# A change to a kernel

A Trainium2 kernel in raw Bass. Each change is traced through the code before it is run; then its result is given, and at the end why.

## The inputs

From the reference program:

~~~python
kernel_name = 'mk_gnn_ffn_d2_gnn_r16_6e0166'
~~~

The reference program's inputs, by name, type and shape:

~~~text
x: float32 [6250, 256]
src: int32 [100000]
dst: int32 [100000]
edge_attr_64: float32 [100000, 64]
edge_weight: float32 [100000]
L0_gnn_w_self: float32 [256, 256]
L0_gnn_w_neigh: float32 [256, 256]
L0_ffn_sW1: float32 [256, 256]
L0_ffn_sb1: float32 [256]
L0_ffn_sW2: float32 [256, 128]
L0_ffn_sb2: float32 [128]
L0_ffn_sW3: float32 [128, 256]
L0_ffn_sb3: float32 [256]
L0_ffn_eW1: float32 [4, 256, 128]
L0_ffn_eb1: float32 [4, 128]
L0_ffn_eW2: float32 [4, 128, 64]
L0_ffn_eb2: float32 [4, 64]
L0_ffn_eW3: float32 [4, 64, 256]
L0_ffn_eb3: float32 [4, 256]
L0_ffn_gW: float32 [256, 4]
L0_ffn_gb: float32 [4]
L1_gnn_u: float32 [64, 128]
L1_gnn_W1: float32 [448, 512]
L1_gnn_b1: float32 [512]
L1_gnn_W2: float32 [512, 256]
L1_gnn_b2: float32 [256]
L1_ffn_Wg: float32 [8, 256]
L1_ffn_bg: float32 [8]
L1_ffn_W1: float32 [8, 1024, 256]
L1_ffn_b1: float32 [8, 1024]
L1_ffn_W2: float32 [8, 256, 1024]
L1_ffn_b2: float32 [8, 256]
~~~

## The kernel

This version passes the check below. Parts that the changes do not touch are left out, as marked.

~~~python
import concourse.bass as bass
from concourse import mybir
from contextlib import ExitStack
import itertools
import math
P = 128
D = 256
N = 6250
NT = -(-N // P)
NP = NT * P
G = 7
NG = NT // G
E = 100000
RUN = 4
# ... lines 15 to 19 left out
SLOTS = 7
ITS = RUNS // SLOTS
assert ITS * SLOTS == RUNS
# ... lines 23 to 28 left out
assert QC * QJ == NC
# ... lines 30 to 39 left out
assert NI_A % 8 == 0 and FIRST % 8 == 0 and UNTIL % 8 == 0
assert RUNS + NT - 1 <= NI_A <= NI4
# ... lines 42 to 46 left out
assert ITS4 * STEP4 + HALF4 == NL and max(ITEMS4) <= IJ * P
assert COUNT_ITS * SLOTS + 1 == NT + 1
assert COUNT_ITS * SLOTS + NT + 1 - SLOTS <= FIRST
NRANK = RANKS * (UNTIL - FIRST) // 8
assert NRANK >= NT + 1
EA = 64
ER = EA + 2
RING = 8
assert NC + P <= 2 * 512
NX = 8
HX = 1024
# ... lines 58 to 67 stand in the diff
ARENA = 27160
LN_EPS = 1e-5
f32 = mybir.dt.float32
i32 = mybir.dt.int32
bf16 = mybir.dt.bfloat16
ALU = mybir.AluOpType
ACT = mybir.ActivationFunctionType
AX = mybir.AxisListType
ds = bass.ds
class Room:
    def __init__(self, whole, at, end):
        self.whole, self.at, self.end = whole, at, end
    def take(self, shape, dt):
        n = math.prod(shape[1:])
        assert self.at + n <= self.end, (shape, self.at, self.end)
# ... lines 83 to 90 left out
    def __init__(self, engine, sem, base=0):
        self.engine, self.sem, self.base, self.n = engine, sem, base, 0
# ... lines 93 to 101 left out
assert sum(CHAINS, ()) == tuple(range(G))
XN_PARTS = (range(0, 4), range(4, G))
assert NB % 5 == 0
# ... lines 105 to 112 left out
assert QUARTERS == 4 and QUARTERS * SC * NG == NC and 4 * SC // EACH == 28
assert NC % (2 * SC) == 0 and SC % EACH == 0 and 2 * SC % (TURNS * EACH) == 0
def build(nc, a, out):
# ... lines 116 to 120 left out
    def sem(name):
        return ctx.enter_context(nc.semaphore(name))
    def dram(name, shape, dt=f32):
        return nc.dram_tensor(name, shape, dt, kind="Internal").ap()
    with ctx:
        xn_d = dram("xn_rows", [NP, D])
        edges_d = dram("sorted_edges", [EP, ER])
        item_d = dram("item_rows", [2, NL], i32)
        xd_d = dram("dispatched", [NX * CAP + SPARE * P, ED])
        degrees_d = dram("degrees_moved", [NB, P])
        hx_d = dram("hidden_parts", [NG * P, 4 * G * P])
        psum = ctx.enter_context(nc.psum_tensor("psum", [P, 8, 512], f32))
        ident = sb("ident", [P, P])
# ... lines 134 to 145 left out
        pos_i = sb("pos_i", [P, NC], i32, early)
        front = sb("front", [P, 5 * NC], f32, early)
        stage = front[:, 0:2 * SC * ER].rearrange("p (h c f) -> p h c f", h=2, c=SC)
        assert 2 * SC * ER <= 5 * NC
        s_att = [sem(f"attributes_loaded{h}") for h in range(2)]
        s_sca = [sem(f"scattered{turn}") for turn in range(TURNS)]
        s_const = sem("constants")
# ... lines 153 to 175 left out
        def alone(engine):
            engine.sem_inc(s_turn, 1)
# ... lines 178 to 204 left out
        if True:
            it_src = sb("it_src", [P, NC], i32, ph)
            dst_c = sb("dst_c", [P, NC], f32, ph)
            w_c = sb("w_c", [P, NC], f32, ph)
            rows = sb("rows", [P, SLOTS * RUN, D], f32, ph)
# ... lines 210 to 212 left out
            raw_i = shared[0:QC, 3 * QJ * P:5 * QJ * P].bitcast(i32).rearrange("p (n j e) -> p n j e", n=2, j=QJ)
            idx = sb("idx", [P, SLOTS * RUN], i32, ph)
            tile_b0 = sb("tile_b0", [P, NI4 + AHEAD], f32, ph)
            row_i = sb("row_i", [1, 4, NI4 + AHEAD], i32, ph)
            row4_i = sb("row4_i", [1, 2, NL], i32, ph)
            iota_i = sb("iota_i", [P, P], i32, ph)
            dst_i = front[:, 0 * NC:1 * NC].bitcast(i32)
            src_i = front[:, 1 * NC:2 * NC].bitcast(i32)
# ... lines 221 to 226 left out
            thr_i = sb("thr_i", [P, NB + 2], i32, ph)
            item_i = sb("item_i", [P, IJ], i32, ph)
# ... lines 229 to 232 left out
            st_i = sb("st_i", [P, NB + 1], i32, ph)
            up_i = sb("up_i", [P, NB + 1], i32, ph)
            c0_i = sb("c0_i", [P, NB + 1], i32, ph)
            c1_i = sb("c1_i", [P, NB + 1], i32, ph)
# ... lines 237 to 245 left out
            sev_i = sb("sev_i", [P, IJ], i32, ph)
            sev_q = sb("sev_q", [P, IJ], i32, ph)
            base = sb("base", [P, len(SEGMENTS), NRANK], f32, ph)
            bnum = sb("bnum", [P, NRANK], f32, ph)
            bnum_i = sb("bnum_i", [P, NRANK], i32, ph)
# ... lines 251 to 253 left out
            zero = sb("zero", [P, ED], f32, ph)
# ... lines 255 to 271 left out
            with nc.Block() as block:
# ... lines 273 to 295 left out
                def _(pool):
# ... lines 297 to 321 left out
                    def gathers(it, first):
                        for u in range(SLOTS):
# ... lines 324 to 330 left out
                            for c in range(u * RUN, (u + 1) * RUN):
                                pool.indirect_dma_start(
                                    out=rows[:, c, :], out_offset=None, in_=xn_d,
                                    in_offset=bass.IndirectOffsetOnAxis(ap=idx[:, c:c + 1], axis=0)).then_inc(s_gat[u], 16)
# ... lines 335 to 340 left out
                    for c in range(BEGUN):
# ... lines 342 to 344 left out
                        pool.indirect_dma_start(
                            out=edges_d, out_offset=bass.IndirectOffsetOnAxis(ap=pos_i[:, c:c + 1], axis=0),
                            in_=stage[:, 0, c, :], in_offset=None).then_inc(s_sca[batch % TURNS], 16)
                @block.scalar
                def _(act):
                    act.wait_ge(s_own, 2)
                    act.wait_ge(s_const, 7)
                    act.dma_start(xd_d[NX * CAP:NX * CAP + SPARE * P, :].rearrange("(r p) d -> p r d", p=P),
                                  zero[:, :].unsqueeze(1).to_broadcast([P, SPARE, ED])).then_inc(s_xdz, 16)
                    act.dma_start(out["y"][NP:NP + P, :], zero[:, 0:D]).then_inc(s_xdz, 16)
                    def deviation(g):
                        act.wait_ge(s_var, g + 1)
                        nc.scalar.activation(sd[:, :], mv[:, :, 1], ACT.Sqrt, bias=eps[:, :]).then_inc(s_sd, 1)
                    def normalised(g):
# ... lines 359 to 361 left out
                        for k in XN_PARTS[0]:
                            t = g * G + k
                            nc.scalar.activation(xn_st[:, k, :], xr[:, t, :], ACT.Identity,
                                                 bias=nmr[:, t:t + 1], scale=rstd[:, t:t + 1]).then_inc(s_xn[0], 1)
# ... lines 366 to 371 left out
                    def indices(part, first):
                        c0, c1 = IDX_PARTS[part] * RUN, IDX_PARTS[part + 1] * RUN
                        nc.scalar.activation(idx[:, c0:c1], it_src[:, ds(first + c0, c1 - c0)], ACT.Copy).then_inc(s_idx, 1)
# ... lines 375 to 381 left out
                    def source_count(b):
                        act.wait_ge(s_const, 1)
# ... lines 384 to 391 left out
                    def weigh(it, u):
                        act.wait_ge(s_const, 1)
# ... lines 394 to 413 left out
                def _(dve):
# ... lines 415 to 418 left out
                    dve.wait_ge(s_const, 11)
# ... lines 420 to 435 left out
                    def columns(n, to):
                        for h, (j0, j1) in enumerate(COL_PARTS):
                            dve.wait_ge(s_et, 2 * n + h + 1)
                            here = psum[:, 2 * n + h, 0:(j1 - j0) * QC]
                            if n == 0:
                                last = nc.vector.tensor_scalar(to[:, j0 * QC:j1 * QC], here, float(NP - 1), None, ALU.min)
                            else:
                                last = nc.vector.tensor_copy(to[:, j0 * QC:j1 * QC], here)
                            last.then_inc(s_ec, 1)
# ... lines 445 to 594 left out
                    with dve.Fori(FIRST // RING, UNTIL // RING) as it:
                        def ranks(r):
# ... lines 597 to 606 left out
                            nc.vector.copy_predicated(pos[:, :], mask.bitcast(i32), rank[:, :]).then_inc(s_rank, 1)
# ... lines 608 to 619 left out
                def _(pe):
                    pe.sem_inc(s_mm, RING)
                    pe.wait_ge(s_const, 11)
                    def columns(n):
                        for h, (j0, j1) in enumerate(COL_PARTS):
                            for j in range(j0, j1):
                                last = nc.tensor.transpose(psum[:, 2 * n + h, (j - j0) * QC:(j - j0 + 1) * QC], raw_f[:, n, j, :], ident[0:QC, 0:QC])
                            last.then_inc(s_et, 1)
# ... lines 628 to 686 left out
        flat = acc[:, :, :].rearrange("p b d -> p (b d)")
# ... lines 688 to 690 left out
        if True:
# ... lines 692 to 727 left out
            def columns(c):
                return slice(CHAINS[c][0] * P, (CHAINS[c][-1] + 1) * P)
# ... lines 730 to 744 left out
            fw2 = sb("fw2", [P, NX, HX // P, D], f32, weights)
            fb1 = sb("fb1", [P, NX, HX // P], f32, weights)
# ... lines 747 to 820 left out
            with nc.Block() as block:
# ... lines 822 to 872 left out
                def _(pool):
# ... lines 874 to 884 left out
                    for c in range(BEGUN, NC):
# ... lines 886 to 892 left out
                        pool.indirect_dma_start(
                            out=edges_d, out_offset=bass.IndirectOffsetOnAxis(ap=pos_i[:, c:c + 1], axis=0),
                            in_=stage[:, q % 2, c % SC, :], in_offset=None).then_inc(s_sca[turn], 16)
# ... lines 896 to 904 left out
                def _(act):
                    act.wait_ge(s_w3, 16 * 18)
                    act.wait_ge(s_c3, 7)
                    def xn_rows(c, g):
# ... lines 909 to 911 left out
                        for k in CHAINS[c]:
                            t = g * G + k
                            nc.scalar.activation(xs[:, k, :], xr[:, t, :], ACT.Identity,
                                                 bias=nmr[:, t:t + 1], scale=rstd[:, t:t + 1]).then_inc(s_xs, 1)
# ... lines 916 to 923 left out
                    def deviation3(c, g):
                        act.wait_ge(s_v3, nth(c, g) + 1)
                        nc.scalar.activation(ln["sd"][:, span(c)], ln["mv"][:, span(c), 1], ACT.Sqrt, bias=eps[:, :]).then_inc(s_sd3, 1)
                    def ffn_rows(c, g):
# ... lines 928 to 930 left out
                        for k in CHAINS[c]:
                            last = nc.scalar.activation(yr[:, k, :], xr[:, g * G + k, :], ACT.Identity,
                                                        bias=ln["nmr"][:, k:k + 1], scale=ln["rstd"][:, k:k + 1])
                        last.then_inc(s_y, 1)
                    def ffn(c, g):
# ... lines 936 to 940 left out
                        for m in range(6):
# ... lines 942 to 945 left out
                            nc.scalar.activation(h1[:, m, columns(c)], psum[:, 4 * c + m % 3, 0:w], ACT.Relu, bias=b1[:, m:m + 1]).then_inc(s_h1c, 1)
                        for m in range(3):
                            act.wait_ge(s_h2, nth(c, g) * 3 + m + 1)
                            nc.scalar.activation(h2[:, m, columns(c)], psum[:, 4 * c + m, 0:w], ACT.Relu, bias=b2[:, m:m + 1]).then_inc(s_h2c, 1)
                    def deviation4(c, g):
                        act.wait_ge(s_v6, nth(c, g) + 1)
                        nc.scalar.activation(ln["sd"][:, span(c)], ln["mv"][:, span(c), 1], ACT.Sqrt, bias=eps[:, :]).then_inc(s_sd6, 1)
                    def first_rows(c, g):
                        act.wait_ge(s_ln6, nth(c, g) + 1)
                        act.wait_ge(s_t2, 2 * nth(c, g) + 2)
                        for k in CHAINS[c]:
                            last = nc.scalar.activation(yr[:, k, :], xr[:, g * G + k, :], ACT.Identity,
                                                        bias=ln["nmr"][:, k:k + 1], scale=ln["rstd"][:, k:k + 1])
                        last.then_inc(s_a5, 1)
                    def part_out(c, g):
                        w = len(CHAINS[c]) * P
                        for m in range(4):
                            act.wait_ge(s_h5, nth(c, g) * 4 + m + 1)
                            nc.scalar.activation(h1[:, m, columns(c)], psum[:, 4 * c + m % 2, 0:w], ACT.Copy).then_inc(s_hc5, 1)
                        act.wait_ge(s_hc5, nth(c, g) * 4 + 4)
                        act.dma_start(hx_d[g * P:(g + 1) * P, :].rearrange("p (m n) -> p m n", m=4)[:, :, columns(c)],
                                      h1[:, 0:4, columns(c)]).then_inc(s_hxo[c], 16)
# ... lines 968 to 1000 left out
                    act.dma_start(tile_bi[:, :], item_d[0:1, :].partition_broadcast(P).squeeze(1)).then_inc(s_rst, 16)
# ... lines 1002 to 1025 left out
                def _(pe):
                    pe.wait_ge(s_w3, 16 * 18)
                    pe.wait_ge(s_c3, 7)
                    def gnn(c, g):
                        n = len(CHAINS[c])
                        def transposes(i):
# ... lines 1032 to 1035 left out
                            for j in range(4):
                                rows = xs[:, k, j * P:(j + 1) * P] if j < 2 else acc[:, g * G + k, (j - 2) * P:(j - 1) * P]
# ... lines 1038 to 1060 left out
                    def ffn(c, g):
# ... lines 1062 to 1095 left out
                        for q in range(2):
                            pe.wait_ge(s_h2c, nth(c, g) * 3 + q + 1)
                            nc.tensor.matmul(psum[:, b + q, 0:w], pair[:, q, :], cfT[0:4, columns(c)], start=True, stop=True).then_inc(s_gbr, 1)
# ... lines 1099 to 1106 left out
                    def part(c, g):
                        w, b = len(CHAINS[c]) * P, 4 * c
                        pe.wait_ge(s_a5, nth(c, g) + 1)
                        turn(c, 0, s_t5)
                        pe.wait_ge(s_tc5, 2 * nth(c, g) + 2)
                        for m in range(4):
                            if m >= 2:
                                pe.wait_ge(s_hc5, nth(c, g) * 4 + m - 1)
                            for j in range(2):
                                last = nc.tensor.matmul(psum[:, b + m % 2, 0:w], gw1[:, j, m, :], yT[:, j, columns(c)], start=j == 0, stop=j == 1)
                            last.then_inc(s_h5, 1)
                    for g in range(NG + 1):
# ... lines 1119 to 1126 left out
                        if g:
                            part(1, g - 1)
# ... lines 1129 to 1137 left out
                    with pe.Fori(0, ITS4) as it:
# ... lines 1139 to 1143 left out
                    nc.tensor.transpose(psum[:, HALF4, 0:NB], degrees[:, :], ident[0:NB, 0:NB]).then_inc(s_deg, 1)
                @block.vector
                def _(dve):
# ... lines 1147 to 1197 left out
                    def gates(c, g):
# ... lines 1199 to 1216 left out
                        nc.vector.tensor_copy(cfT[:, columns(c)], psum[0:5, 4 * c + 3, 0:w]).then_inc(s_cTc, 1)
                        for q in range(2):
                            dve.wait_ge(s_gbr, nth(c, g) * 2 + q + 1)
                            dve.wait_ge(s_h2c, nth(c, g) * 3 + q + 2)
                            here = h2[:, 1 + q, columns(c)]
# ... lines 1222 to 1276 left out
                    def onehots(it, u):
                        dve.wait_ge(s_row4[u], it * 16 + 16)
                        dve.wait_ge(s_prd, STEP4 - RING + it * STEP4 + u + 1)
                        nc.vector.scalar_tensor_tensor(
                            hot4[:, u % RING, :, :], iota4.unsqueeze(1).to_broadcast([P, RUN, P]), tile_b[:, ds(it * STEP4 + u, 1)],
                            rows4[:, u, :, EA + 1:EA + 2].bitcast(i32).to_broadcast([P, RUN, P]), ALU.add, ALU.is_equal).then_inc(s_one, 1)
                    for u in range(HALF4):
                        onehots(0, u)
                    def add(it, u, tile):
                        dve.wait_ge(s_prd, STEP4 + it * STEP4 + u + 1)
                        dve.wait_ge(s_add, RING + it * STEP4 + u)
                        there = aggT[:, ds(tile, 1), :].squeeze(1)
                        nc.vector.tensor_tensor(there, there, psum[0:EA + 1, bank4(u), 0:P], ALU.add).then_inc(s_add, 1)
                    def tiles_of(first):
                        return nc.values_load_multi_w_load_instructions(
                            items4[0:1, ds(first, HALF4)], [mybir.EngineType.DVE], min_val=0, max_val=NB - 1,
                            skip_runtime_bounds_check_because="a tile's number is a count of at most NB - 1 buckets")[1]
                    with dve.Fori(0, ITS4) as it:
# ... lines 1295 to 1318 left out
        if True:
            def part(whole, first, *shape):
                n = math.prod(shape)
                names = "abc"[:len(shape)]
                return whole[:, first:first + n].rearrange(f"p ({' '.join(names)}) -> p {' '.join(names)}",
                                                           **dict(zip(names[1:], shape[1:])))
            flat = sums[:, :, :].rearrange("p b n -> p (b n)")
            fb2 = part(flat, 0, NX, D)
            zero8 = flat[:, NX * D:NX * D + ED]
            ge8 = part(flat[0:1, :], NX * D + ED, NTAB, NX)
            after = itertools.accumulate([NX * D + ED + NTAB * NX, NTAB, NTAB, NTAB, NTAB] + [NX] * 6 + [2 * (NX + 1), NX + 1, NX, 2 * NX]
                                         + [2 * (NX + 1)] * 2 + [4 * (NX + 1)])
            off_f, row_b = part(flat[0:1, :], next(after), NTAB), part(flat[0:1, :], next(after), NTAB)
            etab, rtab = part(flat[0:1, :], next(after), NTAB).bitcast(i32), part(flat[0:1, :], next(after), NTAB).bitcast(i32)
            part_f, pad_f, nb_f = part(flat, next(after), NX), part(flat, next(after), NX), part(flat, next(after), NX)
            pad_i, nb_i, nb_s = (part(flat, first, NX).bitcast(i32) for first in itertools.islice(after, 3))
            end8, used8 = part(flat, next(after), 2, NX + 1), part(flat, next(after), NX + 1)
            more8, jump8 = part(flat, next(after), NX), part(flat, next(after), 2, NX)
            early, meta = part(flat, next(after), 2, 1 + NX), part(flat, next(after), 2, 1 + NX)
# ... lines 1338 to 1346 stand in the diff
            wide_xT = xr[:, 0:2, :]
            wide_hT = xr[:, 2:2 + HX // P, :]
            wide_w = xr[:, 6 + HX // P:6 + HX // P + 4 * HX // D, :].rearrange("p (u c m) d -> p u c (m d)", u=2, c=2)
            wide_y = xr[:, 2 + HX // P:6 + HX // P, :].rearrange("p (u h) d -> p u h d", u=2)
            s_in = [sem(f"block_loaded{u}") for u in range(2)]
            s_wn = [sem(f"block_weights_loaded{u}") for u in range(2)]
# ... lines 1353 to 1361 stand in the diff
            s_yb = sem("block_rows")
            s_meta = sem("block_tokens_copied")
            s_yw = sem("block_rows_weighted")
            s_yo = sem("block_summed")
            M = HX // P
            TURNED = NWIDE + 1
            LOADED = (NWIDE + 2) // 2 * 32
            HALF_M = M // 2 * NWIDE
            ADDED = 2 * NWIDE
            NARROW = NWIDE + 2
            LAST = NX * CAP + (SPARE - 1) * P
# ... lines 1373 to 1384 left out
            with nc.Block() as block:
                @block.sync
                def _(sp):
                    def second_weights(e):
                        sp.dma_start(fw2[:, e, :, :], a["f_W2"][e].rearrange("(m p) n -> p m n", p=P)).then_inc(s_w7, 16)
# ... lines 1390 to 1397 left out
                    with nc.allow_non_contiguous_dma(reason="the experts' biases by hidden unit"):
                        sp.dma_start(fb1[:, :, :], a["f_b1"].rearrange("e (m p) -> p e m", p=P)).then_inc(s_w7, 16)
# ... lines 1400 to 1402 left out
                    sp.dma_start(fb2, a["f_b2"].partition_broadcast(P)).then_inc(s_w7, 16)
# ... lines 1404 to 1406 left out
                    def expert(j):
                        return sp.value_load(etab[0:1, ds(j, 1)], min_val=0, max_val=NX - 1)
                    def weights_of(e, u, signal):
                        sp.dma_start(wide_w[:, u, :, :], a["f_W1"][ds(e, 1), :, :].squeeze(0).rearrange("(c p) n -> p c n", p=P)).then_inc(signal, 16)
                    def load_wide(j, u):
                        first = sp.value_load(rtab[0:1, ds(j, 1)], min_val=0, max_val=LAST - P)
                        sp.dma_start(wide_x[:, u, :, :], xd_d[ds(first, W), :].rearrange("(p h) d -> p h d", h=2)).then_inc(s_in[u], 16)
                    for u in range(2):
                        weights_of(expert(u), u, s_in[u])
# ... lines 1416 to 1418 left out
                    with sp.Fori(0, NWIDE // 2 - 1) as it:
                        for u in range(2):
                            j = it * 2 + u + 2
                            e = expert(j)
                            sp.wait_ge(s_xc, j)
                            load_wide(j, u)
                            weights_of(e, u, s_in[u])
                    sp.wait_ge(s_pad, 16 * NX)
                    def load_narrow(j, u):
                        first = sp.value_load(rtab[0:1, ds(j + NARROW, 1)], min_val=0, max_val=LAST)
                        sp.dma_start(xb[:, u, :], xd_d[ds(first, P), :]).then_inc(s_in[u], 16)
                    for u in range(2):
                        sp.wait_ge(s_in[u], 16 * NWIDE)
                        sp.sem_inc(s_in[u], 32)
                        load_narrow(u, u)
# ... lines 1434 to 1451 stand in the diff
                    pool.iota(run_i[:, :], pattern=[[CAP, NX]], base=-1, channel_multiplier=0).then_inc(s_c5, 1)
                    pool.iota(token[:, :], pattern=[[P, NT]], base=0, channel_multiplier=1).then_inc(s_c5, 1)
                    pool.iota(off_i[:, 0:NWIDE + 2], pattern=[[W, NWIDE + 2]], base=0, channel_multiplier=0).then_inc(s_c5, 1)
                    pool.iota(off_i[:, NWIDE + 2:NTAB], pattern=[[P, NBLK + 2]], base=0, channel_multiplier=0).then_inc(s_c5, 1)
                    pool.iota(part_i[:, :], pattern=[[0, NX]], base=0, channel_multiplier=1).then_inc(s_c5, 1)
                    def dispatch(g):
                        pool.wait_ge(s_pl7, g + 1)
                        for k in range(G):
                            for n in range(2):
                                pool.indirect_dma_start(
                                    out=xd_d, out_offset=bass.IndirectOffsetOnAxis(ap=id6[:, g % 3, n, k:k + 1], axis=0),
                                    in_=xs6[:, g % 3, k, :], in_offset=None).then_inc(s_dp[k], 16)
# ... lines 1464 to 1472 left out
                    pool.iota(zero8[:, D:D + 1].bitcast(i32), pattern=[[0, 1]], base=NP, channel_multiplier=1).then_inc(s_c5, 1)
# ... lines 1474 to 1476 left out
                    for e in range(NX):
                        pool.indirect_dma_start(out=xd_d, out_offset=bass.IndirectOffsetOnAxis(ap=pad_i[:, e:e + 1], axis=0),
                                                in_=zero8, in_offset=None).then_inc(s_pad, 16)
# ... lines 1480 to 1483 left out
                    def wide_tokens(j, u):
                        pool.wait_ge(s_xc, j + 1)
                        alone(pool)
                        pool.tensor_copy(wide_meta[:, u, :, :], wide_early[:, u, :, :]).then_inc(s_meta, 1)
                    wide_tokens(0, 0)
                    with pool.Fori(0, NWIDE // 2) as it:
                        for u in range(2):
                            j = it * 2 + u
                            wide_tokens(j + 1, 1 - u)
                            for h in range(2):
                                pool.wait_ge(s_yw, j * 2 + h + 1)
                                alone(pool)
                                pool.indirect_dma_start(
                                    out=out["y"], out_offset=bass.IndirectOffsetOnAxis(ap=wide_meta[:, u, h, 0:1].bitcast(i32), axis=0),
                                    in_=wide_y[:, u, h, :], in_offset=None, compute_op=ALU.add).then_inc(s_yo, 16)
                            pool.wait_ge(s_yo, (j + 1) * 32)
                    def tokens(j, u):
# ... lines 1501 to 1518 stand in the diff
                    def deviation(ln, g, s_v, s_sd):
                        act.wait_ge(s_v, PHASES + g + 1)
                        nc.scalar.activation(ln["sd"][:, :], ln["mv"][:, :, 1], ACT.Sqrt, bias=eps[:, :]).then_inc(s_sd, 1)
                    def node_rows(g):
                        for k in range(G):
                            t = g * G + k
                            last = nc.scalar.activation(spread[:, k, :], ident[:, :], ACT.Copy, scale=rcount[:, ds(t, 1)])
                        last.then_inc(s_a5, 1)
                    def hidden(g):
                        for q in range(8):
                            m, (c0, c1) = q % 4, HALVES[q // 4]
                            act.wait_ge(s_hadd, g * 8 + q + 1)
                            nc.scalar.activation(h5[:, m, c0:c1], h5[:, m, c0:c1], ACT.Relu,
                                                 bias=hbias[:, m:m + 1]).then_inc(s_hc5, 1)
                    def gate_rows(g):
# ... lines 1534 to 1536 left out
                        for k in range(G):
                            nc.scalar.activation(xs6[:, g % 3, k, 0:D], xr[:, ds(g * G + k, 1), :].squeeze(1), ACT.Identity,
                                                 bias=ln6["nmr"][:, k:k + 1], scale=ln6["rstd"][:, k:k + 1]).then_inc(s_y6, 1)
# ... lines 1540 to 1542 left out
                    def gate_columns(g):
                        for k in range(G):
                            act.wait_ge(s_t6, g * G + k + 1)
                            nc.scalar.activation(yT5[:, k % 2, :, :],
                                                 psum[:, k % 2, 0:2 * P].rearrange("p (c n) -> p c n", c=2), ACT.Copy).then_inc(s_tc6, 1)
# ... lines 1548 to 1550 left out
                    hidden(0)
                    act.wait_ge(s_t5, PHASES * 2 + 4)
                    node_rows(2)
                    for g in range(1, NG):
                        deviation(ln6, g - 1, s_v6, s_sd6)
                        gate_rows(g - 1)
                        hidden(g)
# ... lines 1558 to 1571 left out
                    act.sem_inc(s_yb, 1)
                    with act.Fori(0, NWIDE // 2) as it:
                        for u in range(2):
                            j = it * 2 + u
                            e = act.value_load(etab[0:1, ds(j, 1)], min_val=0, max_val=NX - 1)
                            for m in (0, 4):
                                act.wait_ge(s_const, 1)
                                act.wait_ge(s_m1, j * M + m + 2)
                                for i in range(2):
                                    nc.scalar.activation(wide_hT[:, m + i, :], psum[:, 1 + m // 2, i * W:(i + 1) * W], ACT.Relu,
                                                         bias=fb1[:, ds(e, 1), m + i]).then_inc(s_hta, 1)
                            act.wait_ge(s_meta, j + 1)
                            for h in range(2):
                                act.wait_ge(s_const, 1)
# ... lines 1586 to 1611 stand in the diff
                    for m in range(4):
                        last = nc.tensor.matmul(psum[:, 0, m:m + 1], gw1u[:, m, :], u0[:, :], start=True, stop=True)
                    last.then_inc(s_u5, 1)
                    def reciprocals(g):
                        pe.wait_ge(s_a5, PHASES + g + 1)
                        for n, (c0, c1) in enumerate(HALVES):
                            nc.tensor.matmul(psum[0:EA, n, 0:c1 - c0], ones[:, 0:EA], spread[:, c0 // P:c1 // P, :].rearrange("p k n -> p (k n)"),
                                             start=True, stop=True).then_inc(s_t5, 1)
                    def hidden(g):
                        pe.wait_ge(s_tc5, PHASES * 2 + g * 2 + 2)
                        pe.wait_ge(s_x3, g * G)
                        for q in range(8):
                            m, (c0, c1) = q % 4, HALVES[q // 4]
                            if q >= 4:
                                pe.wait_ge(s_hadd, g * 8 + q - 3)
                            mean = aggT[0:EA, ds(g * G + c0 // P, (c1 - c0) // P), :].rearrange("p k n -> p (k n)")
                            nc.tensor.matmul(psum[:, 4 + q % 4, 0:c1 - c0], gw1e[:, m, :], mean, start=True, stop=True).then_inc(s_h5, 1)
# ... lines 1629 to 1642 left out
                    def turn(g, k):
# ... lines 1644 to 1646 left out
                        for c in range(2):
                            last = nc.tensor.transpose(psum[:, k % 2, c * P:(c + 1) * P], xs6[:, g % 3, k, c * P:(c + 1) * P], ident[:, :])
# ... lines 1649 to 1660 left out
                    hidden(0)
# ... lines 1662 to 1664 left out
                    for g in range(1, NG):
                        hidden(g)
# ... lines 1667 to 1688 left out
                    def expert(j):
                        return pe.value_load(etab[0:1, ds(j, 1)], min_val=0, max_val=NX - 1)
                    def wide_transpose(j, u, n):
                        pe.wait_ge(s_in[u], n)
                        if not isinstance(j, int):
                            pe.wait_ge(s_xc, j)
                        for c in range(2):
                            for h in range(2):
                                last = nc.tensor.transpose(psum[:, 0, c * W + h * P:c * W + (h + 1) * P],
                                                           wide_x[:, u, h, c * P:(c + 1) * P], ident[:, :])
# ... lines 1699 to 1701 left out
                    with pe.Fori(0, NWIDE // 2) as it:
                        for u in range(2):
                            j = it * 2 + u
                            e = expert(j)
                            pe.wait_ge(s_xc, j + 1)
                            for m in range(M):
                                for c in range(2):
                                    last = nc.tensor.matmul(psum[:, 1 + m // 2, m % 2 * W:(m % 2 + 1) * W],
                                                            wide_w[:, u, c, m * P:(m + 1) * P], wide_xT[:, c, :],
                                                            start=c == 0, stop=c == 1)
                                last.then_inc(s_m1, 1)
                            wide_transpose(j + 1, 1 - u, it * 32 + 32 + u * 32)
                            for h in range(2):
                                for m in range(M):
                                    if h == 0 and m % 2 == 0:
                                        pe.wait_ge((s_hta, s_htd)[m // 2 % 2], j * (M // 2) + m // 4 * 2 + 2)
                                    if h == 0 and m == 0:
                                        pe.wait_ge(s_yb, j * 2 + 1)
                                    last = nc.tensor.matmul(psum[:, 5 + h, 0:D], wide_hT[:, m, h * P:(h + 1) * P],
                                                            fw2[:, ds(e, 1), m, :].squeeze(1), start=m == 0, stop=m == M - 1)
                                last.then_inc(s_m2, 1)
                    def transpose_x(j, u, n):
                        pe.wait_ge(s_in[u], n + LOADED)
                        pe.wait_ge(s_xc, j + TURNED)
                        for c in range(2):
                            last = nc.tensor.transpose(psum[:, 0, c * P:(c + 1) * P], xb[:, u, c * P:(c + 1) * P], ident[:, :])
                        last.then_inc(s_xt, 1)
# ... lines 1729 to 1760 stand in the diff
                    dve.wait_ge(s_c5, NG + 6)
                    own.add(nc.vector.tensor_copy(rev5[:, :], rev5_i[:, :]))
                    own.add(nc.vector.tensor_copy(run0[:, :], run_i[:, :]))
                    own.add(nc.vector.tensor_copy(run6[:, :], run_i[:, :]))
                    dve.wait_ge(s_u5, 1)
                    nc.vector.tensor_tensor(hbias[:, :], psum[:, 0, 0:4], gb1[:, :], ALU.add).then_inc(s_gl6, 1)
                    def node_columns(g):
                        for n, (c0, c1) in enumerate(HALVES):
                            dve.wait_ge(s_t5, PHASES * 2 + g * 2 + n + 1)
                            mean = aggT[0:EA, ds(g * G + c0 // P, (c1 - c0) // P), :]
# ... lines 1771 to 1777 left out
                    def statistics(g, k):
                        dve.wait_ge(s_x3, g * G + k + 1)
                        last = nc.vector.bn_stats(ln6["stats"][:, k, :], xr[:, ds(g * G + k, 1), :].squeeze(1))
                        if k == G - 1:
                            own.add(last)
                    def node_sums(g, ks):
                        for k in ks:
                            dve.wait_ge(s_o5, g * G + k + 1)
                            x = xr[:, ds(g * G + k, 1), :].squeeze(1)
# ... lines 1787 to 1801 left out
                    def gates(g):
# ... lines 1803 to 1810 left out
                        own.add(nc.vector.tensor_copy(xs6[:, g % 3, :, D].bitcast(i32), token[:, ds(g * G, G)]))
# ... lines 1812 to 1816 left out
                        own.add(nc.vector.tensor_tensor(xs6[:, g % 3, :, D + 1:ED], gt5["sc"][:, :, :], gt5["sc2"][:, :, :], ALU.add))
# ... lines 1818 to 1856 left out
                    nc.vector.memset(zero8[:, D + 1:ED], 0.0).then_inc(s_n7, 1)
# ... lines 1858 to 1873 left out
                    own.add(nc.vector.tensor_scalar(end8[:, 0, 1:NX + 1], jump8[:, 0, :], float(NWIDE), float(W), ALU.min, ALU.mult))
# ... lines 1875 to 1890 left out
                    def kinds():
                        return ((0, 0, NWIDE + 2), (1, NWIDE + 2, NTAB))
# ... lines 1893 to 1898 left out
                    own.add(nc.vector.tensor_copy(etab[:, :], row_b[:, :]))
# ... lines 1900 to 1904 left out
                    own.add(nc.vector.tensor_scalar(off_f[:, NWIDE + 2:NTAB], off_f[:, NWIDE + 2:NTAB], used8[0:1, 0:1], None, ALU.add))
# ... lines 1906 to 1913 left out
                    def wide_columns(j, u):
                        dve.wait_ge(s_xt, j + 1)
                        if not isinstance(j, int):
                            dve.wait_ge(s_meta, j)
                        nc.vector.tensor_copy(wide_early[:, u, :, :], wide_x[:, u, :, D:ED])
                        nc.vector.tensor_copy(wide_xT[:, :, :].rearrange("p c n -> p (c n)"), psum[:, 0, :]).then_inc(s_xc, 1)
                    wide_columns(0, 0)
                    with dve.Fori(0, NWIDE // 2) as it:
                        for u in range(2):
                            j = it * 2 + u
                            e = dve.value_load(etab[0:1, ds(j, 1)], min_val=0, max_val=NX - 1)
                            for m in (2, 6):
                                dve.wait_ge(s_m1, j * M + m + 2)
                                for i in range(2):
                                    nc.vector.tensor_scalar(wide_hT[:, m + i, :], psum[:, 1 + m // 2, i * W:(i + 1) * W], fb1[:, ds(e, 1), m + i],
                                                            0.0, ALU.add, ALU.max).then_inc(s_htd, 1)
                            wide_columns(j + 1, 1 - u)
                            dve.wait_ge(s_meta, j + 1)
                            for h in range(2):
                                dve.wait_ge(s_m2, j * 2 + h + 1)
                                nc.vector.tensor_tensor(wide_y[:, u, h, :], psum[:, 5 + h, 0:D], fb2[:, ds(e, 1), :].squeeze(1),
                                                        ALU.add).then_inc(s_yb, 1)
                    def columns(j, u):
                        dve.wait_ge(s_xt, j + 1 + TURNED)
                        if not isinstance(j, int):
# ... lines 1939 to 1964 stand in the diff
    from concourse import mybir as _mybir
    from concourse.bass_utils import run_bass_kernel_spmd as _run
    given = {name: _np.asarray(v) for name, v in inputs.items()}
    arrays = {
        "x": _np.pad(given["x"], ((0, NP - N), (0, 0))),
        "src": _np.pad(given["src"], (0, EP - E), constant_values=PAD_KEY),
        "dst": _np.pad(given["dst"], (0, EP - E), constant_values=PAD_KEY),
        "w": _np.pad(given["edge_weight"], (0, EP - E)),
        "attr": _np.concatenate([_np.pad(given["edge_attr_64"], ((0, EP - E), (0, 0))), _np.ones((EP, 1), _np.float32),
                                 _np.pad(given["src"], (0, EP - E), constant_values=PAD_KEY).astype(_np.int32).view(_np.float32)[:, None]], axis=1),
# ... lines 1975 to 1996 left out
~~~

## The check

Each version is built for the chip and then run in the instruction-level simulator with its race detector on. The run must end, and the outputs must be finite and agree with the reference within bounds. A version can fail by a data race, a semaphore race, a deadlock, NaN or inf, wrong values, a read of memory that it has not written, or a refusal by the build. The simulator fills memory that was never written with NaN and refuses most reads of bytes that still belong to an earlier tile. The race detector takes semaphore waits and drains, with what follows from them, as order. Queue order serves between TensorE's matmuls and transposes, except in the row-tile case below; on another engine it does not order a compute instruction's write after an earlier compute instruction's read, whatever the distance. It also counts as data races, when nothing orders them, two engines on one PSUM bank and 32-partition quadrant, reads included; two matmuls from different row tiles of one tiling mode into one bank and quadrant; and two Pool instructions in which different Q7 cores both read or both write the same 16 partitions, the cores being counted from each operand's start partition. A wait on an engine's compute instruction covers its earlier compute instructions. Most reads of SBUF or PSUM bytes last written under another tensor's name are refused, padding included.

## Change 1, to the kernel above

~~~diff
--- before.py
+++ after.py
@@ -58,10 +58,9 @@
 W = 2 * P
 NWIDE = -(-(2 * NP - NX * (W - 1)) // W)
 NBLK = (2 * NP - NWIDE * W + NX * (P - 1)) // P
-NBLK += NBLK % 2
 NTAB = NWIDE + 2 + NBLK + 2
 SPARE = NBLK + 2 - (2 * NP - NWIDE * W) // P
-assert NWIDE % 2 == 0 and SPARE * P >= 2 * W and W == D
+assert NWIDE % 2 == 0 and NBLK % 2 == 1 and SPARE * P >= 2 * W and W == D
 CAP = NP + P
 ED = D + 1 + NX
 assert NG % 2 == 1
@@ -1338,9 +1337,8 @@
             wide_early, wide_meta = part(flat, next(after), 2, 2, 1 + NX), part(flat, next(after), 2, 2, 1 + NX)
             flat = hx5[:, :, :].rearrange("p m n -> p (m n)")
             xb = part(flat, 0, 2, ED)
-            hs = flat[:, 2 * ED:2 * ED + HX]
-            hT = part(flat, 2 * ED + HX, HX // P, P)
-            yb = part(flat, 2 * ED + 2 * HX, 2, D)
+            hT = part(flat, 2 * ED, HX // P, P)
+            yb = part(flat, 2 * ED + HX, 2, D)
             flat = h5[:, :, :].rearrange("p m n -> p (m n)")
             xbT = part(flat, 0, 2, 2, P)
             wide_x = part(flat, 4 * P, 2, 2, ED)
@@ -1353,9 +1351,6 @@
             s_xt = sem("block_transposed")
             s_xc = sem("block_columns")
             s_m1 = sem("block_hidden_products")
-            s_hsa = sem("block_hidden_half_a")
-            s_hsd = sem("block_hidden_half_d")
-            s_ht = sem("block_hidden_transposed")
             s_hta = sem("block_relu_a")
             s_htd = sem("block_relu_d")
             s_m2 = sem("block_products")
@@ -1434,18 +1429,17 @@
                         e = expert(NARROW + u)
                         sp.wait_ge(s_xc, NWIDE + u)
                         weights_of(e, u, s_wn[u])
-                    with sp.Fori(0, NBLK // 2) as it:
+                    def next_narrow(j, u):
+                        e = expert(j + 2 + NARROW)
+                        sp.wait_ge(s_xc, j + 1 + TURNED)
+                        load_narrow(j + 2, u)
+                        sp.wait_ge(s_m1, (j + 1) * M + M * NWIDE)
+                        weights_of(e, u, s_wn[u])
+                    with sp.Fori(0, NBLK // 2 - 1) as it:
                         for u in range(2):
-                            j = it * 2 + u
-                            e = expert(j + 2 + NARROW)
-                            sp.wait_ge(s_xc, j + 1 + TURNED)
-                            load_narrow(j + 2, u)
-                            sp.wait_ge(s_m1, j * 2 + 2 + M * NWIDE)
-                            weights_of(e, u, s_wn[u])
+                            next_narrow(it * 2 + u, u)
+                    next_narrow(NBLK - 3, 0)
                     sp.wait_ge(s_yo, 16 * (ADDED + NBLK))
-                    for u in range(2):
-                        sp.wait_ge(s_in[u], LOADED + 16 * (NBLK // 2 + 1))
-                        sp.wait_ge(s_wn[u], 16 * (NBLK // 2 + 1))
                 @block.gpsimd
                 def _(pool):
                     pool.iota(rev5_i[:, :], pattern=[[-1, NX]], base=NX, channel_multiplier=0).then_inc(s_c5, 1)
@@ -1501,18 +1495,19 @@
                         pool.wait_ge(s_xc, j + 1 + TURNED)
                         alone(pool)
                         pool.tensor_copy(meta[:, u, :], early[:, u, :]).then_inc(s_meta, 1)
-                    for u in range(2):
-                        tokens(u, u)
+                    tokens(0, 0)
+                    def narrow_sums(j, u, landed):
+                        pool.wait_ge(s_yw, j + 1 + ADDED)
+                        alone(pool)
+                        pool.indirect_dma_start(
+                            out=out["y"], out_offset=bass.IndirectOffsetOnAxis(ap=meta[:, u, 0:1].bitcast(i32), axis=0),
+                            in_=yb[:, u, :], in_offset=None, compute_op=ALU.add).then_inc(s_yo, 16)
+                        pool.wait_ge(s_yo, landed + 16 * ADDED)
                     with pool.Fori(0, NBLK // 2) as it:
                         for u in range(2):
-                            j = it * 2 + u
-                            pool.wait_ge(s_yw, j + 1 + ADDED)
-                            alone(pool)
-                            pool.indirect_dma_start(
-                                out=out["y"], out_offset=bass.IndirectOffsetOnAxis(ap=meta[:, u, 0:1].bitcast(i32), axis=0),
-                                in_=yb[:, u, :], in_offset=None, compute_op=ALU.add).then_inc(s_yo, 16)
-                            pool.wait_ge(s_yo, it * 32 + u * 16 + 16 + 16 * ADDED)
-                            tokens(j + 2, u)
+                            tokens(it * 2 + u + 1, 1 - u)
+                            narrow_sums(it * 2 + u, u, it * 32 + u * 16 + 16)
+                    narrow_sums(NBLK - 1, 0, NBLK * 16)
                 @block.scalar
                 def _(act):
                     act.wait_ge(s_w3, 16 * (18 + 8))
@@ -1586,26 +1581,22 @@
                                 act.wait_ge(s_yb, j * 2 + h + 2)
                                 nc.scalar.activation(wide_y[:, u, h, :], wide_y[:, u, h, :], ACT.Copy,
                                                      scale=wide_meta[:, u, h, ds(e + 1, 1)]).then_inc(s_yw, 1)
-                    def copy_hidden(j):
-                        act.wait_ge(s_m1, 2 * j + 1 + M * NWIDE)
-                        nc.scalar.activation(hs[:, 0:512], psum[:, 1, :], ACT.Copy).then_inc(s_hsa, 1)
-                    copy_hidden(0)
+                    def narrow(j, u):
+                        e = act.value_load(etab[0:1, ds(j + NARROW, 1)], min_val=0, max_val=NX - 1)
+                        for m in (0, 4):
+                            act.wait_ge(s_const, 1)
+                            act.wait_ge(s_m1, j * M + m + 2 + M * NWIDE)
+                            for i in range(2):
+                                nc.scalar.activation(hT[:, m + i, :], psum[:, 1 + 2 * u + m // 4, (m % 4 + i) * P:(m % 4 + i + 1) * P], ACT.Relu,
+                                                     bias=fb1[:, ds(e, 1), m + i]).then_inc(s_hta, 1)
+                        act.wait_ge(s_yb, j + 2 + ADDED)
+                        act.wait_ge(s_const, 1)
+                        act.wait_ge(s_meta, j + 1 + TURNED)
+                        nc.scalar.activation(yb[:, u, :], yb[:, u, :], ACT.Copy, scale=meta[:, u, ds(e + 1, 1)]).then_inc(s_yw, 1)
                     with act.Fori(0, NBLK // 2) as it:
                         for u in range(2):
-                            j = it * 2 + u
-                            e = act.value_load(etab[0:1, ds(j + NARROW, 1)], min_val=0, max_val=NX - 1)
-                            act.wait_ge(s_ht, 2 * j + 1)
-                            act.wait_ge(s_const, 1)
-                            act.wait_ge(s_m2, j + ADDED)
-                            for m in range(4):
-                                nc.scalar.activation(hT[:, m, :], psum[:, 3, m * P:(m + 1) * P], ACT.Relu,
-                                                     bias=fb1[:, ds(e, 1), m]).then_inc(s_hta, 1)
-                            act.wait_ge(s_ht, 2 * j + 2)
-                            copy_hidden(j + 1)
-                            act.wait_ge(s_yb, j + 2 + ADDED)
-                            act.wait_ge(s_const, 1)
-                            act.wait_ge(s_meta, j + 1 + TURNED)
-                            nc.scalar.activation(yb[:, u, :], yb[:, u, :], ACT.Copy, scale=meta[:, u, ds(e + 1, 1)]).then_inc(s_yw, 1)
+                            narrow(it * 2 + u, u)
+                    narrow(NBLK - 1, 0)
                 @block.tensor
                 def _(pe):
                     pe.wait_ge(s_w3, 16 * (18 + 8))
@@ -1729,32 +1720,30 @@
                     def hidden(j, u, n):
                         pe.wait_ge(s_xc, j + 1 + TURNED)
                         pe.wait_ge(s_wn[u], n)
-                        for half in range(2):
+                        for m in range(M):
                             for c in range(2):
-                                last = nc.tensor.matmul(psum[:, 1 + half, :], xbT[:, u, c, :],
-                                                        wide_w[:, u, c, half * 512:(half + 1) * 512], start=c == 0, stop=c == 1)
+                                last = nc.tensor.matmul(psum[:, 1 + 2 * u + m // 4, m % 4 * P:(m % 4 + 1) * P],
+                                                        wide_w[:, u, c, m * P:(m + 1) * P], xbT[:, u, c, :], start=c == 0, stop=c == 1)
                             last.then_inc(s_m1, 1)
+                    def rows(j, u, e):
+                        for m in range(M):
+                            if m % 2 == 0:
+                                pe.wait_ge((s_hta, s_htd)[m // 2 % 2], j * (M // 2) + m // 4 * 2 + 2 + HALF_M)
+                            if m == 0:
+                                pe.wait_ge(s_yb, j + ADDED)
+                            last = nc.tensor.matmul(psum[:, 5 + u, 0:D], hT[:, m, :], fw2[:, ds(e, 1), m, :].squeeze(1), start=m == 0, stop=m == M - 1)
+                        last.then_inc(s_m2, 1)
                     transpose_x(0, 0, 16)
-                    transpose_x(1, 1, 16)
-                    hidden(0, 0, 16)
                     with pe.Fori(0, NBLK // 2) as it:
                         for u in range(2):
                             j = it * 2 + u
-                            pe.wait_ge(s_hsa, j + 1)
-                            pe.wait_ge(s_hsd, j + 1)
-                            for m in range(M):
-                                last = nc.tensor.transpose(psum[:, 3 + m // 4, m % 4 * P:(m % 4 + 1) * P], hs[:, m * P:(m + 1) * P], ident[:, :])
-                                if m % 4 == 3:
-                                    last.then_inc(s_ht, 1)
-                            transpose_x(j + 2, u, it * 16 + 32)
-                            hidden(j + 1, 1 - u, it * 16 + 16 + u * 16)
                             now = expert(j + NARROW)
-                            pe.wait_ge(s_hta, j * 4 + 4 + HALF_M)
-                            pe.wait_ge(s_htd, j * 4 + 4 + HALF_M)
-                            pe.wait_ge(s_yb, j + 1 + ADDED)
-                            for m in range(M):
-                                last = nc.tensor.matmul(psum[:, 5, 0:D], hT[:, m, :], fw2[:, ds(now, 1), m, :].squeeze(1), start=m == 0, stop=m == M - 1)
-                            last.then_inc(s_m2, 1)
+                            hidden(j, u, it * 16 + 16)
+                            transpose_x(j + 1, 1 - u, it * 16 + 16 + u * 16)
+                            rows(j, u, now)
+                    now = expert(NBLK - 1 + NARROW)
+                    hidden(NBLK - 1, 0, NBLK // 2 * 16 + 16)
+                    rows(NBLK - 1, 0, now)
                 @block.vector
                 def _(dve):
                     own = Chain(dve, s_own5)
@@ -1939,26 +1928,23 @@
                             dve.wait_ge(s_meta, j - 1 + TURNED)
                         nc.vector.tensor_copy(early[:, u, :], xb[:, u, D:ED])
                         nc.vector.tensor_copy(xbT[:, u, :, :].rearrange("p c n -> p (c n)"), psum[:, 0, 0:2 * P]).then_inc(s_xc, 1)
-                    def copy_hidden(j):
-                        dve.wait_ge(s_m1, 2 * j + 2 + M * NWIDE)
-                        nc.vector.tensor_copy(hs[:, 512:1024], psum[:, 2, :]).then_inc(s_hsd, 1)
                     columns(0, 0)
-                    columns(1, 1)
-                    copy_hidden(0)
+                    def narrow(j, u, more=True):
+                        e = dve.value_load(etab[0:1, ds(j + NARROW, 1)], min_val=0, max_val=NX - 1)
+                        for m in (2, 6):
+                            dve.wait_ge(s_m1, j * M + m + 2 + M * NWIDE)
+                            for i in range(2):
+                                nc.vector.tensor_scalar(hT[:, m + i, :], psum[:, 1 + 2 * u + m // 4, (m % 4 + i) * P:(m % 4 + i + 1) * P],
+                                                        fb1[:, ds(e, 1), m + i], 0.0, ALU.add, ALU.max).then_inc(s_htd, 1)
+                        if more:
+                            columns(j + 1, 1 - u)
+                        dve.wait_ge(s_meta, j + 1 + TURNED)
+                        dve.wait_ge(s_m2, j + 1 + ADDED)
+                        nc.vector.tensor_tensor(yb[:, u, :], psum[:, 5 + u, 0:D], fb2[:, ds(e, 1), :].squeeze(1), ALU.add).then_inc(s_yb, 1)
                     with dve.Fori(0, NBLK // 2) as it:
                         for u in range(2):
-                            j = it * 2 + u
-                            e = dve.value_load(etab[0:1, ds(j + NARROW, 1)], min_val=0, max_val=NX - 1)
-                            dve.wait_ge(s_ht, 2 * j + 2)
-                            dve.wait_ge(s_m2, j + ADDED)
-                            for m in range(4, M):
-                                nc.vector.tensor_scalar(hT[:, m, :], psum[:, 4, (m - 4) * P:(m - 3) * P], fb1[:, ds(e, 1), m], 0.0,
-                                                        ALU.add, ALU.max).then_inc(s_htd, 1)
-                            columns(j + 2, u)
-                            copy_hidden(j + 1)
-                            dve.wait_ge(s_m2, j + 1 + ADDED)
-                            dve.wait_ge(s_meta, j + 1 + TURNED)
-                            nc.vector.tensor_tensor(yb[:, u, :], psum[:, 5, 0:D], fb2[:, ds(e, 1), :].squeeze(1), ALU.add).then_inc(s_yb, 1)
+                            narrow(it * 2 + u, u)
+                    narrow(NBLK - 1, 0, False)
 def kernel(**inputs):
     import numpy as _np
     import concourse.bacc as _bacc
~~~

### Trace

1. Hunks in order.
- Constants: NBLK is no longer rounded up to even, which also changes NTAB, SPARE and LAST.
- hx5 layout: `hs` goes; `hT` starts at 2*ED and `yb` at 2*ED + HX.
- Semaphores s_hsa, s_hsd and s_ht go.
- Sync: `next_narrow` runs over NBLK // 2 - 1 trips plus one call, its s_m1 wait counts M per block, and the final s_in and s_wn waits go.
- Pool: `tokens` runs one block ahead, `narrow_sums` is split out, and there is a tail call.
- Scalar: `narrow` applies Relu from banks 1 + 2u + m // 4 into hT for m in (0, 4).
- Tensor: `hidden` makes transposed products directly into those banks; `rows` writes bank 5 + u.
- Vector: `narrow` does m in (2, 6), then the next block's `columns`, then the yb add.

2. Constants. NT = 49, NP = 6272. NWIDE = ceil((12544 - 2040) / 256) = 42. NBLK = (12544 - 10752 + 1016) // 128 = 21, odd as asserted. NTAB = 44 + 23 = 67, SPARE = 23 - 14 = 9, and 9 * 128 = 1152 is at least 512. Are 21 narrow blocks enough? The remainder is 1792 rows over eight experts, at most (1792 + 1016) // 128 = 21 blocks. Enough.

3. Sync counts. TURNED = 43, LOADED = 704, M = 8. The loop has 9 trips, j = 0..17, then `next_narrow(18, 0)`, so blocks 0..20 are loaded. The table index 20 + 44 = 64 is below 67. Slot 0 gets 11 loads and slot 1 gets 10. For j = 0, xb[0] is reloaded after s_xc >= 44, when `columns(0)` is done, and wide_w[0] after s_m1 >= 8 + 336, when `hidden(0)` is done. The removed final waits covered loads nobody consumed; do consumers exist for all loads now? PE's last waits are s_in[0] >= 704 + 176 and s_wn[0] >= 176, which is 11 loads. All are consumed.

4. PE counts. For j = 0: `hidden(0, 0, 16)`, `transpose_x(1, 1, 16)`, `rows(0)`. For j = 9 (it 4, u 1): s_wn[1] >= 80, its fifth load, and transposing block 10 needs s_in[0] at 704 + 96, its sixth. For j = 19: the transpose of block 20 needs 704 + 176. The tail waits s_wn[0] >= 176. These agree with step 3.

5. Pool. `tokens(0,0)`, then tokens 1, sums 0, tokens 2, sums 1, up to tokens 20, sums 19, then sums 20 with landed = 336. meta[1 - u] is rewritten for j + 1 only after sums j - 1 waited s_yw >= j + 84 and its DMA landed, so both readers are finished. Does tokens-ahead deadlock? It needs `columns(j + 1)`, which needs the transpose that PE issues before `rows(j)`; DVE's s_meta wait there is for tokens j - 1, already issued. No cycle appears.

6. Reuse of hT, xbT and yb. hT is rewritten for j after an s_m1 count of `hidden(j)`, which PE issues after `rows(j - 1)`; matmuls complete in program order, so the old reads are done. xbT of slot 1 - u is rewritten after the transpose of j + 1, issued after `hidden(j)`, hence after `hidden(j - 1)`. yb[u] is rewritten after s_meta >= j + 1 + TURNED, and tokens j follows the landing of sums j - 2. All three are covered.

7. `rows` counts. s_yb stands at 85 after the wide phase, from the initial one plus 84. `rows(0)` needs bank 5 free: s_yb >= 84 covers the h = 0 add of block 41. `rows(1)` needs 85 for bank 6. For j = 2, 86 is the add of block 0. The relu wait at j = 0, m = 0 is s_hta >= 170; 168 come from wide blocks (four each), plus two. Right.

8. The hidden banks inside one block. PE runs m = 0..7 with `psum[:, 1 + 2 * u + m // 4, (m % 4) ...]`. With u = 0, m = 0..3 all lie in bank 1 and m = 4..7 in bank 2. Each m increments s_m1 once. ACT waits `j * M + m + 2 + M * NWIDE`; at j = 0, m = 0 that is 338, met once m = 0 and m = 1 are complete. It then reads bank 1, columns 0..255. What holds PE from writing m = 2 and m = 3 into bank 1, columns 256..511, at that moment? `hidden` waits only for s_xc and s_wn, before its loop. No wait stands between m = 1 and m = 2. So a TensorE write and a ScalarE read share one bank over all quadrants with no order. The Trainium skill's PSUM page states that such a pair collides even on disjoint columns, and that the guard must go by bank and quadrant.

9. ACT against DVE. DVE's m = 2 wait is 340, after which it reads bank 1, columns 256..511. ACT's two Relu instructions on columns 0..255 of bank 1 have no relation to it except s_m1: neither engine waits on the other's s_hta or s_htd before these reads. That is a second unordered pair, reads on both sides, which the check also counts. The wide code differs: `1 + m // 2` gives ACT banks 1 and 3 and DVE banks 2 and 4, each bank finished before its reader starts. With 128-wide columns and m // 4, that separation is gone. Bank 2 repeats it with m = 4, 5 (ACT) and m = 6, 7 (PE still writing, then DVE).

10. Other places. Between blocks, `hidden(j + 2)` returns to the banks of j only after `rows(j)` waited for all four relus of each engine. At the start, the wide phase's relus of block 41 were waited for before its own second products. Operands are legal: fp32 matmuls from SBUF, ACT and DVE reading PSUM. The smaller hx5 layout ends earlier than before, so space is not a concern. Exact accumulation also holds: each m starts and stops before the next start clears the bank's bits.

11. Weighing. The counts, the odd tail and the buffer reuse hold. The fault is the bank sharing of steps 8 and 9, present in every narrow block on every schedule because no semaphore relates the accesses. Values might even come out right in simulation, yet the race detector should report two engines on one PSUM bank first, PE's m = 2 product against ACT's m = 0 Relu read. The forecast is a data race.

Verdict before the run: it fails with a data race (chance of passing: 4 in 100).

### Result

The version failed with a data race.

~~~text
PsumBankConflict: PSUM bank conflict (core 0): Activation READ(psum) and the earlier PE WRITE(psum) both use PSUM bank 1, partitions 0-31, and nothing orders them: the earlier instruction is PE instruction #5781 and engine Activation is only synchronized with PE instructions through #5777.
Prior Instruction I-15016 :  PE Matmult out=[dt.float32@psum_set+896:[[4096, 128], [1, 128]]] in=[dt.float32@arena_set+22170:[[27160, 128], [1, 128]], dt.float32@xr_set+4992:[[12544, 128], [1, 128]]] start_tensor_calc=False stop_tensor_calc=True tile_size=(128, 128) tile_position=(0, 0)  update:S[block_hidden_products]++1
Current Instruction I-13821 : ACT Activation out=[dt.float32@arena_set+18988:[[27160, 128], [1, 128]]] in=[dt.float32@psum_set+512:[[4096, 128], [1, 128]], dt.float32@arena_set:R[Activation_tmp_13819][[27160, 128], [8, 1]], 1, 0] func=ActivationFunctionType.Relu  update:S[block_relu_a]++1
~~~

## Trying a fix

Step 8 found this: PE #5781 writes `psum_set+896`, bank 1's fourth slot (m = 3), while Activation, synchronized through #5777 (m = 1), reads from 512. Step 9's pair has the same cause. Each pair of products needs its own bank; `rows(j)` already frees banks 1 to 4.

~~~diff
--- before.py
+++ after.py
@@ -1588,5 +1588,5 @@
                             act.wait_ge(s_m1, j * M + m + 2 + M * NWIDE)
                             for i in range(2):
-                                nc.scalar.activation(hT[:, m + i, :], psum[:, 1 + 2 * u + m // 4, (m % 4 + i) * P:(m % 4 + i + 1) * P], ACT.Relu,
+                                nc.scalar.activation(hT[:, m + i, :], psum[:, 1 + m // 2, i * P:(i + 1) * P], ACT.Relu,
                                                      bias=fb1[:, ds(e, 1), m + i]).then_inc(s_hta, 1)
                         act.wait_ge(s_yb, j + 2 + ADDED)
@@ -1723,5 +1723,5 @@
                         for m in range(M):
                             for c in range(2):
-                                last = nc.tensor.matmul(psum[:, 1 + 2 * u + m // 4, m % 4 * P:(m % 4 + 1) * P],
+                                last = nc.tensor.matmul(psum[:, 1 + m // 2, m % 2 * P:(m % 2 + 1) * P],
                                                         wide_w[:, u, c, m * P:(m + 1) * P], xbT[:, u, c, :], start=c == 0, stop=c == 1)
                             last.then_inc(s_m1, 1)
@@ -1935,5 +1935,5 @@
                             dve.wait_ge(s_m1, j * M + m + 2 + M * NWIDE)
                             for i in range(2):
-                                nc.vector.tensor_scalar(hT[:, m + i, :], psum[:, 1 + 2 * u + m // 4, (m % 4 + i) * P:(m % 4 + i + 1) * P],
+                                nc.vector.tensor_scalar(hT[:, m + i, :], psum[:, 1 + m // 2, i * P:(i + 1) * P],
                                                         fb1[:, ds(e, 1), m + i], 0.0, ALU.add, ALU.max).then_inc(s_htd, 1)
                         if more:
~~~

ACT now reads banks 1 and 3, DVE banks 2 and 4, each after its s_m1 wait covers both products there. The new risk is that consecutive blocks share banks 1 to 4. `hidden(j + 1)` follows `rows(j)`, which waits for all eight relus of block j, and wide block 41 is covered likewise. Banks 0, 5 and 6 and all counts stay as they are. A fault hidden in the odd tail or a left-out line remains possible, but a pass is likely. Chance of passing: 88 in 100.

The patched version passed the check.

The run confirms that this layout, counts and odd tail included, passes the check; it was not run on a chip, and no hunk was tested alone. The patch cures the fault and adds no wait. "Each pair of products needs its own bank" is stricter than the rule: the fault could also be cured by waits that order each read against every product in its bank and the two readers against each other. It gives up the alternation of hidden banks by `u`, but no overlap: `rows(j)` already held `hidden(j + 1)` until all relus of block j. The tail calls use the same mended lines, so no other place needs mending.

## Why change 1 failed

The deciding rule, from the Trainium skill's PSUM page and the check, is that two engines need an order per bank and quadrant, even for disjoint columns and for two reads. Before change 1, ACT copied bank 1 and DVE bank 2, each after its whole half was written.

A chip could go wrong as well, where the accesses overlap in time: the page reports `PSUM_COLLISION` and mostly wrong data for a colliding read.

The trace in hindsight. Step 8 decided it, and the patched version passed with only the bank and column expressions changed.

One detail of step 11 is false: "PE's m = 2 product against ACT's m = 0 Relu read" is not the pair reported. The write is at column 384 of bank 1, hence m = 3; m = 2 would be at +768. Engine, bank and cause are unchanged.

Step 9's second pair, ACT and DVE both reading bank 1, follows from the same lines but is not named by the message. The patched version lacks it.

The counts recomputed (NBLK 21, LOADED 704, s_yb 85, relu wait 170) hold, and the patched version keeps those lines. Step 10's return to the banks of j now comes at `hidden(j + 1)`, guarded by the same waits in `rows(j)`.

One remark in step 3 is too broad: "The removed final waits covered loads nobody consumed". Before change 1, with NBLK 22, PE still ran `transpose_x` on blocks 22 and 23 and `hidden` on block 22, so of the last loads only the weights of block 23 had no reader; the forecast does not rest on it.

To carry over. When a change packs several matmul products into one PSUM bank, check, for each 32-partition quadrant of that bank, that every read by another engine is ordered, before or after, against every product written there, not only against those whose columns it reads, and that the reads of two engines are ordered as well.
